# A change to a kernel

A Trainium2 kernel in Tile. Each change is traced through the code before it is run; then its result is given, and at the end why.

## The inputs

From the reference program:

~~~python
kernel_name = 'mk_conv_seq_d2_conv_nchw64_a5f704'
~~~

The reference program's inputs, by name, type and shape:

~~~text
x: float32 [8, 64, 64, 64]
L0_conv_wq: float32 [64, 64]
L0_conv_bq: float32 [64]
L0_conv_wk: float32 [64, 64]
L0_conv_bk: float32 [64]
L0_conv_wv: float32 [64, 64]
L0_conv_bv: float32 [64]
L1_conv_move1: float32 [1, 64, 1, 1]
L1_conv_w1: float32 [64, 64, 1, 1]
L1_conv_cb1: float32 [64]
L1_conv_gamma1: float32 [64]
L1_conv_beta1: float32 [64]
L1_conv_rm1: float32 [64]
L1_conv_rv1: float32 [64]
L1_conv_move3: float32 [1, 64, 1, 1]
L1_conv_w3: float32 [64, 64, 3, 3]
L1_conv_cb3: float32 [64]
L1_conv_gamma3: float32 [64]
L1_conv_beta3: float32 [64]
L1_conv_rm3: float32 [64]
L1_conv_rv3: float32 [64]
L1_conv_move5: float32 [1, 64, 1, 1]
L1_conv_w5: float32 [64, 64, 5, 5]
L1_conv_cb5: float32 [64]
L1_conv_gamma5: float32 [64]
L1_conv_beta5: float32 [64]
L1_conv_rm5: float32 [64]
L1_conv_rv5: float32 [64]
L1_conv_gw: float32 [64, 16]
L1_conv_gb: float32 [64]
~~~

## The kernel

This version passes the check below. Lines that stand in the diff are not repeated here, as marked.

~~~python
from contextlib import ExitStack
import concourse.bass as bass
import concourse.tile as tile
from concourse import mybir
from concourse._compat import with_exitstack
from concourse.masks import make_identity
F32 = mybir.dt.float32
BF16 = mybir.dt.bfloat16
I32 = mybir.dt.int32
AF = mybir.ActivationFunctionType
ALU = mybir.AluOpType
AX = mybir.AxisListType
PSUM = bass.MemoryType.PSUM
P = 128
C = 64
HH = 64
N = HH * HH
KS = (1, 3, 5)
QB = 512
NQ = N // QB
NK = N // P
# ... lines 22 to 30 stand in the diff
    of = out.rearrange("b c h w -> (b c) (h w)")
    img = [slice(0, C), slice(C, P)]
    cp = ctx.enter_context(tc.tile_pool(name="const", bufs=1))
# ... lines 34 to 40 stand in the diff
    ps_m = ctx.enter_context(tc.tile_pool(name="ps_m", bufs=2, space=PSUM))
    def m_tile(name):
        return ps_m.tile([P, QB], F32, tag="m", name=name)
    def load_x(name, rows):
        xt = xp.tile([P, N], F32, tag="x", name=f"x_{name}")
# ... lines 46 to 219 stand in the diff
            for h in range(2):
                for b in range(2):
                    nc.tensor.matmul(
                        ps[img[h], b, :],
                        self.x[img[b], bass.ds(j * P + h * H, H)],
                        self.q[qb][img[b], :],
                        start=True,
                        stop=neg is None,
                    )
            if neg is not None:
                for b in range(2):
                    nc.tensor.matmul(ps[:, b, :], ones[img[b], :], neg[img[b], :], start=False, stop=True)
            e = ep.tile([P, 2, QB], F32, tag="e", name=f"e_{self.name}_{qb}_{j}")
            nc.scalar.activation(e, ps, AF.Exp, scale=1.0 / 8.0)
            return e
        def weighted(self, qb, j, e):
            if j == 0:
                self.acc[qb] = ps_a.tile([P, 2, QB], F32, tag="acc", name=f"acc_{self.name}_{qb}")
            for b in range(2):
                for h in range(2):
                    nc.tensor.matmul(
                        self.acc[qb][img[b], h, :],
                        self.v[img[h], j, img[b]],
                        e[img[h], b, :],
                        start=(j == 0),
                        stop=(j == NK - 1),
                    )
        def summed(self, qb, j, e):
# ... lines 248 to 262 stand in the diff
            for b in range(2):
                nc.tensor.matmul(self.sums_p[img[b], :], ones[:, 0:C], es[:, b, :], start=True, stop=True)
        def reciprocals(self, qb, part):
            if part == 0:
# ... lines 267 to 319 stand in the diff
                nc.scalar.activation(self.s[qb], self.z[0], AF.Identity, bias=shift, scale=scale[:, 0:1])
                if qb == 0:
                    self.gap = self.tile(sm, "gap", 0, (P, NQ))
                return
            gap = dict(accum_out=self.gap[:, qb : qb + 1]) if n == 2 else {}
# ... lines 325 to 335 stand in the diff
            nc.vector.reciprocal(self.gt, self.gt)
        def store(self, qb, rows):
            s = self.s.pop(qb)
            nc.vector.scalar_tensor_tensor(s, s, self.gt, self.x2.pop(qb), ALU.mult, ALU.add)
            nc.sync.dma_start(out=of[rows, bass.ts(qb, QB)], in_=s)
    def rows_of(pr):
        return slice(pr * P, (pr + 1) * P)
# ... lines 343 to 417 stand in the diff
            at = plan(g)
            p = pairs[pr]
            for j in range(NK):
                new = (p, qb, j, p.scores(qb, j))
                if pending is not None:
                    pending[0].weighted(*pending[1:])
                    pending[0].summed(*pending[1:])
                for f, a in at.pop(j, ()):
                    f(*a)
                pending = new
# ... lines 428 to 450 stand in the diff
    nc.vector.tensor_scalar(nb_, nb_, 0.0, None, ALU.is_equal)
    pb = m_tile("pb")
    nc.tensor.matmul(pb[:, 0:1], ones, nb_, start=True, stop=True)
    good = sm.tile([P, 1], I32, tag="good", name="good")
    nc.vector.tensor_copy(good, pb[:, 0:1])
    n_good = nc.values_load(good[0:1, 0:1])
    with tc.If(n_good < P):
        neg = sm.tile([P, QB], F32, tag="neg", bufs=1, name="neg")
        nc.vector.memset(neg, 0.0)
        with tc.For_i(0, n_pairs * P, P) as row:
            rows = bass.ds(row, P)
# ... lines 462 to 482 stand in the diff
                for h in range(QB // P):
                    part = sm.tile([P, 2, NQ], F32, tag="part", name=f"part_{qb}_{h}")
                    for kb_ in range(NQ):
                        ps = ps_s.tile([P, 2, QB], F32, tag="s", name=f"px_{qb}_{h}_{kb_}")
                        for b in range(2):
                            nc.tensor.matmul(
                                ps[:, b, :],
                                p.q[qb][img[b], bass.ts(h, P)],
                                p.x[img[b], bass.ts(kb_, QB)],
                                start=True,
                                stop=True,
                            )
                        nc.vector.tensor_reduce(part[:, :, kb_], ps, AX.X, ALU.max)
                    nm = sm.tile([P, 2], F32, tag="nmx", name=f"nmx_{qb}_{h}")
                    nc.vector.tensor_reduce(nm, part, AX.X, ALU.max, negate=True)
                    pn = m_tile(f"pn_{qb}_{h}")
                    for b in range(2):
                        nc.tensor.matmul(
                            pn[C * b : C * b + 1, 0:P], nm[:, b : b + 1], ident, start=True, stop=True
                        )
                        nc.vector.tensor_copy(
                            neg[C * b : C * b + 1, bass.ts(h, P)], pn[C * b : C * b + 1, 0:P]
                        )
                for j in range(NK):
                    e = p.scores(qb, j, neg)
                    p.weighted(qb, j, e)
                    p.summed(qb, j, e)
                p.weighted_out(qb)
# ... lines 511 to 525 stand in the diff
def kernel(**inputs):
    import numpy as np
    import concourse.bacc as bacc
    from concourse.bass_utils import run_bass_kernel_spmd
    def twice(w):
        a, b = w.shape
        z = np.zeros((2 * a, 2 * b), w.dtype)
        z[:a, :b] = w
        z[a:, b:] = w
        return z
    def conv(name):
        return np.asarray(inputs["L1_conv_" + name])
    lin = {n: np.asarray(inputs["L0_conv_" + n]) for n in ("wq", "wk", "wv", "bq", "bv")}
    groups = 4
    cg = C // groups
    order = np.arange(C).reshape(cg, groups).T.reshape(C)
    gw, gb = conv("gw"), conv("gb")
    gate_w = np.zeros((C, C), gw.dtype)
    for new, old in enumerate(order):
        g = old // cg
        gate_w[g * cg : (g + 1) * cg, new] = gw[old]
# ... lines 547 to 552 stand in the diff
        "wk": twice(lin["wk"]),
        "wv": twice(lin["wv"].T),
        "vecs": np.concatenate([vecs, vecs], axis=0),
# ... lines 556 to 561 stand in the diff
    nc = bacc.Bacc("TRN2", target_bir_lowering=False, num_devices=1)
    args = [
        nc.dram_tensor(n, a.shape, mybir.dt.from_np(a.dtype), kind="ExternalInput").ap()
        for n, a in arrays.items()
    ]
    res = nc.dram_tensor("out", arrays["in_x"].shape, F32, kind="ExternalOutput").ap()
    with tile.TileContext(nc) as tc:
        conv_seq_kernel(tc, *args, res)
    r = run_bass_kernel_spmd(nc, [arrays], core_ids=[0])
    return r.results[0]["out"]
~~~

## The check

Each version is built for the chip and then run in the instruction-level simulator with its race detector on. The run must end, and the outputs must be finite and agree with the reference within bounds. A version can fail by a data race, a semaphore race, a deadlock, NaN or inf, wrong values, a read of memory that it has not written, or a refusal by the build. The simulator fills memory that was never written with NaN and refuses most reads of bytes that still belong to an earlier tile. Tile gives a tile its slot at its first write; tiles of one tag take their slots in the order in which the code first writes them, while other ready work may be reordered; a deadlock over slots is found when the kernel is built.

## Change 1, to the kernel above

~~~diff
--- before.py
+++ after.py
@@ -22,9 +22,11 @@
 ROWS = QB // HH
 H = C
 BN_EPS = 1e-5
+TAPS = [[(r, m) for r in range(k) for m in range((k + 1) // 2)] for k in KS]
+N_PAIRS = sum(len(t) for t in TAPS)
 LOW, HIGH = 1e-20, 1e20
 @with_exitstack
-def conv_seq_kernel(ctx, tc, x, wq, wk, wv, vecs, w1, w3, w5, gw, out):
+def conv_seq_kernel(ctx, tc, x, wq, wk, wv, vecs, w1, w3, w5, wt2, gw, out):
     nc = tc.nc
     n_pairs = x.shape[0] * x.shape[1] // P
     xf = x.rearrange("b c h w -> (b c) (h w)")
@@ -34,7 +36,7 @@
     xp = ctx.enter_context(tc.tile_pool(name="xp", bufs=2))
     bp = ctx.enter_context(tc.tile_pool(name="blocks", bufs=10))
     ep = ctx.enter_context(tc.tile_pool(name="ep", bufs=4))
-    fp = ctx.enter_context(tc.tile_pool(name="fp", bufs=2))
+    fp = ctx.enter_context(tc.tile_pool(name="fp", bufs=1))
     sm = ctx.enter_context(tc.tile_pool(name="small", bufs=2))
     ps_s = ctx.enter_context(tc.tile_pool(name="ps_s", bufs=2, space=PSUM))
     ps_a = ctx.enter_context(tc.tile_pool(name="ps_a", bufs=1, space=PSUM))
@@ -46,174 +48,239 @@
         for c in range(4):
             nc.sync.dma_start(out=xt[:, bass.ts(c, N // 4)], in_=xf[rows, bass.ts(c, N // 4)])
         return xt
-    xt = load_x("0", slice(0, P))
     wq_s = cp.tile([P, P], F32, tag="wq", name="wq_s")
     wk_s = cp.tile([P, P], F32, tag="wk", name="wk_s")
     wv_s = cp.tile([P, P], F32, tag="wv", name="wv_s")
     gw_s = cp.tile([P, P], F32, tag="gw", name="gw_s")
     vec = cp.tile([P, 21], F32, tag="vec", name="vec")
-    for t, src in ((wq_s, wq), (wk_s, wk), (wv_s, wv), (vec, vecs), (gw_s, gw)):
+    for t, src in ((wq_s, wq), (wk_s, wk), (vec, vecs), (wv_s, wv)):
         nc.scalar.dma_start(out=t, in_=src)
+    w_all = xp.tile([P, 35 * C], F32, tag="x", name="w_all")
+    w_two = xp.tile([P, N_PAIRS, 2, C], F32, tag="v", name="w_two")
+    xt = load_x("0", slice(0, P))
+    taps = [slice(0, C), slice(C, 10 * C), slice(10 * C, 35 * C)]
+    for n in (2, 1, 0):
+        for h in range(2):
+            nc.sync.dma_start(
+                out=w_all[img[h], taps[n]], in_=(w1, w3, w5)[n].rearrange("o i a b -> o (i a b)")
+            )
+    nc.sync.dma_start(out=w_two, in_=wt2)
+    nc.sync.dma_start(out=gw_s, in_=gw)
     move, cb, gamma = vec[:, 0:3], vec[:, 3:6], vec[:, 6:9]
     beta, rm, rv = vec[:, 9:12], vec[:, 12:15], vec[:, 15:18]
     bq_s, bv_s, gb_s = vec[:, 18:19], vec[:, 19:20], vec[:, 20:21]
+    ones = cp.tile([P, P], F32, tag="ones", name="ones")
+    nc.vector.memset(ones, 1.0)
     ident = cp.tile([P, P], F32, tag="ident", name="ident")
     make_identity(nc, ident)
-    ident_b = cp.tile([P, P], BF16, tag="identb", name="ident_b")
-    nc.vector.tensor_copy(ident_b, ident)
-    ones = cp.tile([P, P], F32, tag="ones", name="ones")
-    nc.vector.memset(ones, 1.0)
-    mm = cp.tile([P, P], F32, tag="mm", name="mm")
-    t = m_tile("mm_p")
-    nc.tensor.matmul(t[:, 0:P], wq_s, wk_s, start=True, stop=True)
-    nc.tensor.matmul(t[:, P : P + 1], wk_s, bq_s, start=True, stop=True)
-    nc.vector.tensor_copy(mm, t[:, 0:P])
-    kb = cp.tile([P, 1], F32, tag="kb", name="kb")
-    nc.vector.tensor_copy(kb, t[:, P : P + 1])
-    bv2 = cp.tile([P, 1], F32, tag="bv2", name="bv2")
-    nc.vector.tensor_scalar(bv2, bv_s, 2.0, None, ALU.mult)
-    ngb = cp.tile([P, 1], F32, tag="ngb", name="ngb")
-    nc.vector.tensor_scalar(ngb, gb_s, -1.0, None, ALU.mult)
     wu = cp.tile([P, P], F32, tag="wu", name="wu")
     nc.gpsimd.memset(wu, 0.0)
     bad = cp.tile([P, QB], F32, tag="bad", name="bad")
     nc.gpsimd.memset(bad, 0.0)
+    wt = [cp.tile([P, len(tp), 2, C], BF16, tag=f"wt{n}", name=f"wt{n}") for n, tp in enumerate(TAPS)]
+    for t in wt:
+        nc.gpsimd.memset(t, 0.0)
     pads = [k // 2 for k in KS]
     sy = [None] + [
         cp.tile([P, 2, HH + k - 1, HH + k - 1], BF16, tag=f"s{k}", name=f"s{k}") for k in KS[1:]
     ]
     for t in sy[1:]:
         nc.gpsimd.memset(t, 0.0)
-    wt = []
+    mm = cp.tile([P, P], F32, tag="mm", name="mm")
+    kb = cp.tile([P, 1], F32, tag="kb", name="kb")
+    bv2 = cp.tile([P, 1], F32, tag="bv2", name="bv2")
+    ngb = cp.tile([P, 1], F32, tag="ngb", name="ngb")
+    inv = cp.tile([P, 3], F32, tag="inv", name="inv")
+    def projections():
+        t = m_tile("mm_p")
+        nc.tensor.matmul(t[:, 0:P], wq_s, wk_s, start=True, stop=True)
+        nc.tensor.matmul(t[:, P : P + 1], wk_s, bq_s, start=True, stop=True)
+        nc.vector.tensor_copy(mm, t[:, 0:P])
+        nc.vector.tensor_copy(kb, t[:, P : P + 1])
+        nc.vector.tensor_scalar(bv2, bv_s, 2.0, None, ALU.mult)
+        nc.vector.tensor_scalar(ngb, gb_s, -1.0, None, ALU.mult)
+        nc.vector.tensor_scalar(inv, rv, BN_EPS, None, ALU.add)
+        nc.scalar.activation(inv, inv, AF.Sqrt)
     sf = cp.tile([P, 3], F32, tag="sf", name="sf")
-    taps = [slice(0, C), slice(C, 10 * C), slice(10 * C, 35 * C)]
-    w_all = xp.tile([P, 35 * C], F32, tag="v", name="w_all")
-    sg_all = xp.tile([C, 35 * C], BF16, tag="x", name="sg_all")
-    for n, (k, w) in enumerate(zip(KS, (w1, w3, w5))):
-        kk = k * k
-        ws, sg = w_all[:, taps[n]], sg_all[:, taps[n]].rearrange("p (k c) -> p k c", c=C)
-        for h in range(2):
-            nc.scalar.dma_start(out=ws[img[h]], in_=w.rearrange("o i a b -> o (i a b)"))
-        nm = sm.tile([P, 1], F32, tag="nm", name=f"nm{k}")
-        nc.vector.tensor_reduce(nm, ws, AX.X, ALU.add, negate=True)
-        nc.vector.tensor_scalar(nm, nm, 1.0 / (C * kk), None, ALU.mult)
-        nc.vector.tensor_reduce(sf[:, n : n + 1], ws, AX.X, ALU.add, apply_absolute_value=True)
-        nc.vector.tensor_scalar(sf[:, n : n + 1], sf[:, n : n + 1], 1.0 / (C * kk), None, ALU.mult)
-        nc.scalar.activation(
-            sg, ws[0:C].rearrange("p (c k) -> p k c", k=kk), AF.Sign, bias=nm[0:C]
+    nm = cp.tile([P, 3], F32, tag="nm", name="nm")
+    def weight_mean(n):
+        one = slice(n, n + 1)
+        nc.vector.tensor_reduce(nm[:, one], w_all[:, taps[n]], AX.X, ALU.add, negate=True)
+        nc.vector.tensor_scalar(nm[:, one], nm[:, one], 1.0 / (C * KS[n] ** 2), None, ALU.mult)
+    def weight_scale(n):
+        one = slice(n, n + 1)
+        nc.vector.tensor_reduce(
+            sf[:, one], w_all[:, taps[n]], AX.X, ALU.add, apply_absolute_value=True
         )
-        pairs = [(r, m) for r in range(k) for m in range((k + 1) // 2)]
-        wn = cp.tile([P, len(pairs), 2, C], BF16, tag=f"wt{k}", name=f"wt{k}")
-        nc.gpsimd.memset(wn, 0.0)
-        wt.append(wn)
-        for i0 in range(0, len(pairs), 4):
-            some = pairs[i0 : i0 + 4]
-            pt = m_tile(f"pt{k}_{i0}")
-            ptv = pt.rearrange("p (i b c) -> p i b c", b=2, c=C)
-            for i, (r, m) in enumerate(some):
-                for b in range(2):
-                    for s in range(2):
-                        if 2 * m + s < k:
-                            half = img[b if s == 0 else 1 - b]
-                            nc.tensor.matmul(
-                                ptv[half, i, b, :],
-                                sg[:, r * k + 2 * m + s, :],
-                                ident_b[0:C, 0:C],
-                                start=True,
-                                stop=True,
-                            )
-            for i, (r, m) in enumerate(some):
-                for b in range(2):
-                    halves = slice(0, P) if 2 * m + 1 < k else img[b]
-                    nc.vector.tensor_copy(wn[halves, i0 + i, b, :], ptv[halves, i, b, :])
-    inv = cp.tile([P, 3], F32, tag="inv", name="inv")
-    nc.vector.tensor_scalar(inv, rv, BN_EPS, None, ALU.add)
-    nc.scalar.activation(inv, inv, AF.Sqrt)
-    nc.vector.reciprocal(inv, inv)
-    nc.vector.tensor_tensor(inv, inv, gamma, ALU.mult)
+        nc.vector.tensor_scalar(sf[:, one], sf[:, one], 1.0 / (C * KS[n] ** 2), None, ALU.mult)
     scale = cp.tile([P, 3], F32, tag="scale", name="scale")
-    nc.vector.tensor_tensor(scale, inv, sf, ALU.mult)
     sh3 = cp.tile([P, 3], F32, tag="sh3", name="sh3")
-    nc.vector.tensor_tensor(sh3, cb, rm, ALU.subtract)
-    nc.vector.tensor_tensor(sh3, sh3, inv, ALU.mult)
-    nc.vector.tensor_tensor(sh3, sh3, beta, ALU.add)
     shift = cp.tile([P, 1], F32, tag="shift", name="shift")
-    nc.vector.tensor_reduce(shift, sh3, AX.X, ALU.add)
+    def norms():
+        nc.vector.reciprocal(inv, inv)
+        nc.vector.tensor_tensor(inv, inv, gamma, ALU.mult)
+        nc.vector.tensor_tensor(scale, inv, sf, ALU.mult)
+        nc.vector.tensor_tensor(sh3, cb, rm, ALU.subtract)
+        nc.vector.tensor_tensor(sh3, sh3, inv, ALU.mult)
+        nc.vector.tensor_tensor(sh3, sh3, beta, ALU.add)
+        nc.vector.tensor_reduce(shift, sh3, AX.X, ALU.add)
+    first_of = [0, len(TAPS[0]), len(TAPS[0]) + len(TAPS[1]), N_PAIRS]
+    diag = cp.tile([C, 3, C], F32, tag="diag", name="diag")
+    nmb = cp.tile([P, 3, C], F32, tag="nmb", name="nmb")
+    def mean_rows():
+        for n in range(3):
+            nc.vector.tensor_scalar(diag[:, n, :], ident[0:C, 0:C], nm[0:C, n : n + 1], None, ALU.mult)
+    def mean_rows_out():
+        pm = m_tile("nmb_p")
+        nc.tensor.matmul(
+            pm[:, 0 : 3 * C], ones[0:C, :], diag.rearrange("p n c -> p (n c)"), start=True, stop=True
+        )
+        nc.vector.tensor_copy(nmb, pm[:, 0 : 3 * C].rearrange("p (n c) -> p n c", c=C))
+    def centre(n):
+        ws = w_two[:, first_of[n] : first_of[n + 1]].rearrange("p t b c -> p (t b) c")
+        nc.vector.tensor_tensor(
+            ws, ws, nmb[:, n : n + 1, :].broadcast_to([P, 2 * len(TAPS[n]), C]), ALU.add
+        )
+    def weight_signs(n):
+        k, h = KS[n], KS[n] // 2
+        ws = w_two[:, first_of[n] : first_of[n + 1]].rearrange("p (r m) b c -> p r m b c", r=k)
+        wn = wt[n].rearrange("p (r m) b c -> p r m b c", r=k)
+        if h:
+            nc.scalar.activation(
+                wn[:, :, 0:h].rearrange("p r m b c -> p r (m b c)"),
+                ws[:, :, 0:h].rearrange("p r m b c -> p r (m b c)"),
+                AF.Sign,
+            )
+        for b in range(2):
+            nc.scalar.activation(wn[img[b], :, h, b, :], ws[img[b], :, h, b, :], AF.Sign)
     class Pair:
         def __init__(self, name, xt):
             self.name, self.x = name, xt
-            self.v = xp.tile([P, NK, P], F32, tag="v", name=f"v_{name}")
             self.xs = sm.tile([P, 4], F32, tag="xs", name=f"xs_{name}")
             self.q, self.x2, self.s, self.y1, self.z, self.acc = {}, {}, {}, {}, {}, {}
-            self.es, self.r, self.eu = {}, {}, {}
+            self.es, self.r = {}, {}
         def tile(self, pool, tag, i, shape=(P, QB), dtype=F32):
             return pool.tile(list(shape), dtype, tag=tag, name=f"{tag}_{self.name}_{i}")
         def mean_part(self, c):
             nc.vector.tensor_reduce(self.xs[:, c : c + 1], self.x[:, bass.ts(c, N // 4)], AX.X, ALU.add)
-        def means(self):
-            xm = self.xm = self.tile(sm, "xm", 0, (P, 1))
-            nc.vector.tensor_reduce(xm, self.xs, AX.X, ALU.add)
-            nc.vector.tensor_scalar(xm, xm, 1.0 / N, None, ALU.mult)
-            pm = m_tile(f"pm_{self.name}")
-            nc.tensor.matmul(pm[:, 0:1], mm, xm, start=True, stop=True)
+        def mean_scores(self):
+            self.pm = m_tile(f"pm_{self.name}")
+            for c in range(4):
+                nc.tensor.matmul(
+                    self.pm[:, 0:1], mm, self.xs[:, c : c + 1], start=(c == 0), stop=(c == 3)
+                )
+        def mean_scores_out(self):
             self.mx = self.tile(sm, "mx", 0, (P, 1))
-            nc.vector.tensor_copy(self.mx, pm[:, 0:1])
-        def unary_weights(self):
+            nc.vector.tensor_scalar(self.mx, self.pm[:, 0:1], 1.0 / N, None, ALU.mult)
+        def value_weights(self):
+            self.v = self.tile(xp, "v", 0, (P, NK, P))
+            wx = self.wx = self.tile(sm, "wx", 0, (P, C + 1))
+            for b in range(2):
+                nc.vector.tensor_copy(wx[img[b], 0:C], wv_s[img[b], img[b]])
+            nc.vector.tensor_tensor(wx[:, C : C + 1], self.mx, kb, ALU.add)
+        def values(self, g, unary=True):
+            pv = ps_s.tile([P, 2, QB], F32, tag="s", name=f"pv_{self.name}_{g}")
+            w = C + 1
+            for i in range(4):
+                for h in range(2):
+                    for b in range(2):
+                        nc.tensor.matmul(
+                            pv[img[h], b, i * w : (i + 1) * w],
+                            self.x[img[b], bass.ds((4 * g + i) * P + h * H, H)],
+                            self.wx[img[b], :],
+                            start=True,
+                            stop=True,
+                        )
+            pvv = pv[:, :, 0 : 4 * w].rearrange("p b (t c) -> p b t c", c=w)
+            nc.scalar.copy(
+                self.v[:, 4 * g : 4 * g + 4, :].rearrange("p t (b c) -> p b t c", b=2),
+                pvv[:, :, :, 0:C],
+            )
+            if unary:
+                if g == 0:
+                    self.eu = self.tile(sm, "eu", 0, (P, 2, NK))
+                nc.scalar.activation(
+                    self.eu[:, :, 4 * g : 4 * g + 4], pvv[:, :, :, C], AF.Exp
+                )
+        def unary_part(self, g):
+            t = self.tile(sm, "cl", g)
+            tv = t.rearrange("p (t b c) -> p b t c", b=2, c=C)
+            nc.vector.tensor_tensor(
+                tv,
+                self.v[:, 4 * g : 4 * g + 4, :].rearrange("p t (b c) -> p b t c", b=2),
+                self.eu[:, :, 4 * g : 4 * g + 4].unsqueeze(3).broadcast_to([P, 2, 4, C]),
+                ALU.mult,
+            )
+            if g == 0:
+                self.vu = t
+            else:
+                if g == 1:
+                    old, self.vu = self.vu, self.tile(fp, "vu", 0)
+                else:
+                    old = self.vu
+                nc.vector.tensor_tensor(self.vu, old, t, ALU.add)
+        def unary_sum(self):
+            su = self.tile(sm, "su2", 0, (P, 2))
+            nc.vector.tensor_reduce(su, self.eu, AX.X, ALU.add)
+            self.eub = self.tile(sm, "cl", "s")[:, 0:P]
+            for b in range(2):
+                nc.vector.tensor_scalar(self.eub[:, img[b]], ones[:, 0:C], su[:, b : b + 1], None, ALU.mult)
+        def unary_end(self):
+            po = self.po = m_tile(f"po_{self.name}")
+            for t in range(4):
+                nc.tensor.matmul(
+                    po[:, 0:1], self.vu[:, bass.ts(t, P)], ones[:, 0:1], start=(t == 0), stop=(t == 3)
+                )
+            nc.tensor.matmul(po[:, 1:2], self.eub, ones[:, 0:1], start=True, stop=True)
+        def unary_out(self):
+            su = self.tile(sm, "su", 0, (P, 1))
+            nc.vector.reciprocal(su, self.po[:, 1:2])
+            self.check(su, 1)
+            self.ou = self.tile(sm, "ou", 0, (P, 1))
+            nc.vector.scalar_tensor_tensor(self.ou, self.po[:, 0:1], su, bv2, ALU.mult, ALU.add)
+        def shifted_unary(self):
             u = self.tile(sm, "u", 0, (P, 1))
             nc.vector.tensor_tensor(u, self.mx, kb, ALU.add)
             for b in range(2):
                 nc.vector.tensor_scalar(wu[img[b], img[b]], ones[img[b], 0:C], u[img[b]], None, ALU.mult)
-            self.us = self.tile(sm, "us", 0, (P, NQ))
-            self.ux = self.tile(sm, "ux", 0, (P, NQ))
-        def unary_logits(self, nb):
-            pu = m_tile(f"pu_{self.name}_{nb}")
-            nc.tensor.matmul(pu, wu, self.x[:, bass.ts(nb, QB)], start=True, stop=True)
-            self.pu = pu
-            return pu
-        def unary_exp(self, nb, bias=0.0):
-            self.eu[nb] = self.tile(fp, "eu", nb)
-            nc.scalar.activation(
-                self.eu[nb], self.pu, AF.Exp, bias=bias, accum_out=self.us[:, nb : nb + 1]
-            )
-        def unary_sum(self, nb):
-            junk = self.tile(fp, "junk", nb)
-            nc.vector.scalar_tensor_tensor(
-                junk, self.eu.pop(nb), 1.0, self.x[:, bass.ts(nb, QB)], ALU.mult, ALU.mult,
-                accum_out=self.ux[:, nb : nb + 1],
-            )
-        def unary_end(self, checked):
-            su = self.tile(sm, "su", 0, (P, 1))
+            us = self.tile(sm, "us", 0, (P, NQ))
+            ux = self.tile(sm, "ux", 0, (P, NQ))
+            um = self.tile(sm, "um", 0, (P, NQ))
+            def logits(nb, again):
+                pu = m_tile(f"pu_{self.name}_{nb}_{again}")
+                nc.tensor.matmul(pu, wu, self.x[:, bass.ts(nb, QB)], start=True, stop=True)
+                return pu
+            for nb in range(NQ):
+                nc.vector.tensor_reduce(um[:, nb : nb + 1], logits(nb, 0), AX.X, ALU.max)
+            top = self.tile(sm, "top", 0, (P, 1))
+            nc.vector.tensor_reduce(top, um, AX.X, ALU.max, negate=True)
+            for nb in range(NQ):
+                one = slice(nb, nb + 1)
+                eu = self.tile(sm, "cl", f"e{nb}")
+                nc.scalar.activation(eu, logits(nb, 1), AF.Exp, bias=top, accum_out=us[:, one])
+                nc.vector.scalar_tensor_tensor(
+                    eu, eu, 1.0, self.x[:, bass.ts(nb, QB)], ALU.mult, ALU.mult, accum_out=ux[:, one]
+                )
+            su = self.tile(sm, "su", 1, (P, 1))
             xu = self.tile(sm, "xu", 0, (P, 1))
-            nc.vector.tensor_reduce(su, self.us, AX.X, ALU.add)
-            nc.vector.tensor_reduce(xu, self.ux, AX.X, ALU.add)
+            nc.vector.tensor_reduce(su, us, AX.X, ALU.add)
+            nc.vector.tensor_reduce(xu, ux, AX.X, ALU.add)
             nc.vector.reciprocal(su, su)
             nc.vector.tensor_tensor(xu, xu, su, ALU.mult)
-            if checked:
-                self.check(su, 1)
-            po = m_tile(f"po_{self.name}")
+            po = m_tile(f"pw_{self.name}")
             nc.tensor.matmul(po[:, 0:1], wv_s, xu, start=True, stop=True)
             self.ou = self.tile(sm, "ou", 0, (P, 1))
             nc.vector.tensor_tensor(self.ou, po[:, 0:1], bv2, ALU.add)
         def check(self, r, w):
-            cl = fp.tile([P, QB], F32, tag="cl", name="cl")
+            cl = fp.tile([P, QB], F32, tag="ck", bufs=1, name="ck")
             nc.gpsimd.tensor_scalar(cl[:, 0:w], r, HIGH, LOW, ALU.min, ALU.max)
             nc.gpsimd.tensor_tensor(cl[:, 0:w], r, cl[:, 0:w], ALU.subtract)
             nc.gpsimd.tensor_tensor(bad[:, 0:w], bad[:, 0:w], cl[:, 0:w], ALU.add)
-        def values(self, g):
-            self.pv = m_tile(f"pv_{self.name}_{g}")
-            for i in range(4):
-                nc.tensor.matmul(
-                    self.pv[:, bass.ts(i, P)], self.x[:, bass.ts(4 * g + i, P)], wv_s, start=True, stop=True
-                )
-        def values_out(self, g):
-            nc.scalar.copy(
-                self.v[:, 4 * g : 4 * g + 4, :], self.pv.rearrange("p (t c) -> p t c", c=P)
-            )
         def queries(self, qb):
             self.pq = m_tile(f"pq_{self.name}_{qb}")
             nc.tensor.matmul(self.pq, mm, self.x[:, bass.ts(qb, QB)], start=True, stop=True)
         def queries_out(self, qb):
-            self.q[qb] = self.tile(fp, "q", qb)
+            self.q[qb] = self.tile(sm, "q", qb)
             nc.vector.tensor_scalar(self.q[qb], self.pq, self.mx, None, ALU.subtract)
         def scores(self, qb, j, neg=None):
             ps = ps_s.tile([P, 2, QB], F32, tag="s", name=f"ps_{self.name}_{qb}_{j}")
@@ -248,15 +315,14 @@
             if j == 0:
                 self.first = e
             elif j == 1:
-                self.es[qb] = self.tile(fp, "es", qb, (P, 2, QB))
+                self.es[qb] = self.tile(sm, "es", qb, (P, 2, QB))
                 nc.vector.tensor_tensor(self.es[qb], self.first, e, ALU.add)
             else:
                 nc.vector.tensor_tensor(self.es[qb], self.es[qb], e, ALU.add)
         def weighted_out(self, qb):
             acc = self.acc[qb]
-            self.acc[qb] = self.tile(fp, "o", qb)
-            nc.scalar.copy(self.acc[qb], acc[:, 0, :])
-            nc.vector.tensor_tensor(self.acc[qb], acc[:, 1, :], self.acc[qb], ALU.add)
+            self.acc[qb] = self.tile(fp, "o", qb, (P, 2, QB))
+            nc.scalar.copy(self.acc[qb], acc)
         def sums(self, qb):
             self.sums_p = m_tile(f"su_{self.name}_{qb}")
             es = self.es.pop(qb)
@@ -267,53 +333,57 @@
                 self.r[qb] = self.tile(fp, "r", qb)
             c = bass.ts(part, P)
             nc.vector.reciprocal(self.r[qb][:, c], self.sums_p[:, c])
-        def finish(self, qb, checked):
-            if checked:
-                self.check(self.r[qb], QB)
-            x2 = self.x2[qb] = self.tile(bp, "x2", qb)
-            nc.vector.tensor_tensor(x2, self.acc.pop(qb), self.r.pop(qb), ALU.mult)
+        def added(self, qb):
+            self.x2[qb] = self.tile(bp, "x2", qb)
+            nc.vector.tensor_tensor(self.x2[qb], self.acc[qb][:, 0, :], self.acc[qb][:, 1, :], ALU.add)
+        def finish(self, qb, cols=slice(0, QB)):
+            x2 = self.x2[qb][:, cols]
+            nc.vector.tensor_tensor(x2, x2, self.r[qb][:, cols], ALU.mult)
             nc.vector.scalar_tensor_tensor(
-                x2, x2, self.ou, self.x[:, bass.ts(qb, QB)], ALU.add, ALU.add
+                x2, x2, self.ou, self.x[:, bass.ts(qb, QB)][:, cols], ALU.add, ALU.add
             )
+        def check_block(self, qb):
+            self.check(self.r[qb], QB)
         def signs(self, qb):
-            self.y1[qb] = sm.tile([P, QB], BF16, tag="y1", bufs=3, name=f"y1_{self.name}_{qb}")
+            self.y1[qb] = sm.tile([P, QB], BF16, tag="y1", bufs=4, name=f"y1_{self.name}_{qb}")
             nc.scalar.activation(self.y1[qb], self.x2[qb], AF.Sign, bias=move[:, 0:1])
-        def signs_wide(self, qb, n):
+        def signs_wide(self, qb, n, r0=0, r1=ROWS):
             pad, w = pads[n], HH + KS[n] - 1
-            rows = slice(qb * ROWS + pad, (qb + 1) * ROWS + pad)
+            rows = slice(qb * ROWS + r0 + pad, qb * ROWS + r1 + pad)
             flat = sy[n].rearrange("p b h w -> p b (h w)")
             a, z = rows.start * w, rows.stop * w
             for b in range(2):
                 nc.scalar.activation(
                     sy[n][img[b], b, rows, pad : pad + HH],
-                    self.x2[qb][img[b]].rearrange("p (h w) -> p h w", w=HH),
+                    self.x2[qb][img[b], r0 * HH : r1 * HH].rearrange("p (h w) -> p h w", w=HH),
                     AF.Sign,
                     bias=move[img[b], n : n + 1],
                 )
             for b in range(2):
                 nc.sync.dma_start(out=flat[img[1 - b], b, a - 1 : z - 1], in_=flat[img[b], b, a:z])
-        def conv(self, qb, n, part=0, parts=1):
-            k = KS[n]
-            if part == 0:
-                self.z[n] = m_tile(f"z{n}_{self.name}_{qb}")
-            if k == 1:
+        def conv(self, qb, n, z):
+            self.z[n] = z
+            for b in range(2):
+                if n == 0:
+                    nc.tensor.matmul(z[img[b], :], wt[0][:, 0, b, :], self.y1[qb], start=True, stop=True)
+            if n == 0:
+                return
+            for i, (r, m) in enumerate(TAPS[n]):
                 for b in range(2):
                     nc.tensor.matmul(
-                        self.z[n][img[b], :], wt[0][:, 0, b, :], self.y1[qb], start=True, stop=True
-                    )
-                return
-            taps = [(r, m) for r in range(k) for m in range((k + 1) // 2)]
-            each = len(taps) // parts
-            for i in range(part * each, (part + 1) * each):
-                r, m = taps[i]
-                for b in range(2):
-                    nc.tensor.matmul(
-                        self.z[n][img[b], :].rearrange("p (h w) -> p h w", w=HH),
+                        z[img[b], :].rearrange("p (h w) -> p h w", w=HH),
                         wt[n][:, i, b, :],
                         sy[n][:, b, bass.ds(qb * ROWS + r, ROWS), 2 * m : 2 * m + HH],
                         start=(i == 0),
-                        stop=(i == len(taps) - 1),
+                        stop=(i == len(TAPS[n]) - 1),
                     )
+        def convs(self, qb, pool, tag):
+            self.conv(qb, 0, m_tile(f"z0_{self.name}_{qb}"))
+            z = pool.tile([P, 2, QB], F32, tag=tag, name=f"z_{self.name}_{qb}")
+            self.conv(qb, 1, z[:, 0, :])
+            self.conv(qb, 2, z[:, 1, :])
+            for n in range(3):
+                self.conv_out(qb, n)
         def conv_out(self, qb, n):
             if n == 0:
                 self.s[qb] = self.tile(bp, "sb", qb)
@@ -325,11 +395,12 @@
             nc.vector.scalar_tensor_tensor(
                 self.s[qb], self.z[n], scale[:, n : n + 1], self.s[qb], ALU.mult, ALU.add, **gap
             )
+        def gate_mean(self):
+            self.ga = self.tile(sm, "ga", 0, (P, 1))
+            nc.vector.tensor_reduce(self.ga, self.gap, AX.X, ALU.add)
         def gate(self):
-            g = self.tile(sm, "g", 0, (P, 1))
-            nc.vector.tensor_reduce(g, self.gap, AX.X, ALU.add)
             pg = m_tile(f"pg_{self.name}")
-            nc.tensor.matmul(pg[:, 0:1], gw_s, g, start=True, stop=True)
+            nc.tensor.matmul(pg[:, 0:1], gw_s, self.ga, start=True, stop=True)
             self.gt = self.tile(sm, "gt", 0, (P, 1))
             nc.scalar.activation(self.gt, pg[:, 0:1], AF.Exp, bias=ngb, scale=-1.0 / N)
             nc.vector.tensor_scalar(self.gt, self.gt, 1.0, None, ALU.add)
@@ -343,75 +414,85 @@
     def attend(pairs):
         pending = None
         n_blocks = n_pairs * NQ
+        def block(g):
+            return pairs[g // NQ], g % NQ
         def plan(g):
             at = {}
             def put(i, f, *a):
                 at.setdefault(i, []).append((f, a))
             pr, qb = divmod(g, NQ)
-            me = pairs[pr] if pr < n_pairs else None
-            if 1 <= g <= n_blocks:
-                p, b = pairs[(g - 1) // NQ], (g - 1) % NQ
-                put(1, p.weighted_out, b)
-                put(2, p.sums, b)
+            def nx():
+                return pairs[pr + 1]
+            if g >= 1:
+                p, b = block(g - 1)
+                put(0, p.weighted_out, b)
+            if qb == 3 and pr >= 1:
+                put(0, pairs[pr - 1].gate)
+            if qb == 4 and pr + 1 < n_pairs:
+                put(0, lambda: nx().mean_scores())
+                put(0, lambda: nx().mean_scores_out())
+                put(1, lambda: nx().value_weights())
+            if qb == 0 and pr >= 1 or g == 1:
+                put(0, pairs[g // NQ].unary_end)
+                put(2, pairs[g // NQ].unary_out)
+            if g == 2:
+                put(0, mean_rows_out)
+            if g + 1 < n_blocks:
+                if qb < NQ - 1:
+                    put(0, pairs[pr].queries, qb + 1)
+                    put(0, pairs[pr].queries_out, qb + 1)
+                else:
+                    put(0, lambda: nx().queries(0))
+                    put(0, lambda: nx().queries_out(0))
+            if g >= 3:
+                put(0, block(g - 3)[0].convs, block(g - 3)[1], ps_a, "acc")
+            if g >= 1:
+                put(0, p.sums, b)
                 for part in range(4):
                     put(3 + part, p.reciprocals, b, part)
-                put(7, p.finish, b, True)
+                put(7, p.added, b)
+                put(8, p.finish, b)
+                put(8, p.check_block, b)
                 put(9, p.signs, b)
                 put(10, p.signs_wide, b, 1)
-                put(11, p.signs_wide, b, 2)
-            if g >= 2:
-                p, b = pairs[(g - 2) // NQ], (g - 2) % NQ
-                put(16, p.conv, b, 0)
-                put(18, p.conv_out, b, 0)
-                put(18, p.conv, b, 1)
-                put(21, p.conv_out, b, 1)
-                for part in range(3):
-                    put(20 + 2 * part, p.conv, b, 2, part, 3)
-                put(26, p.conv_out, b, 2)
-                if b == NQ - 1:
-                    put(28, p.gate)
-            if qb == 2 and 1 <= pr < n_pairs:
+                put(12, p.signs_wide, b, 2)
+            if qb == 2 and pr >= 1:
+                put(20, pairs[pr - 1].gate_mean)
+            if qb == 3 and pr >= 1:
                 for i in range(NQ):
-                    put(1 + 3 * i, pairs[pr - 1].store, i, rows_of(pr - 1))
-            if me is None:
-                return at
-            if g + 1 < n_blocks:
-                p, b = pairs[(g + 1) // NQ], (g + 1) % NQ
-                if p is not None:
-                    put(26, p.queries, b)
-                    put(29, p.queries_out, b)
-                else:
-                    put(26, lambda: pairs[pr + 1].queries(0))
-                    put(29, lambda: pairs[pr + 1].queries_out(0))
-            if pr == 0 and qb == 0:
-                put(0, me.unary_weights)
-                for nb in range(NQ):
-                    put(2 + 3 * nb, me.unary_logits, nb)
-                    put(2 + 3 * nb, me.unary_exp, nb)
-                    put(4 + 3 * nb, me.unary_sum, nb)
-                put(30, me.unary_end, True)
-            elif qb == 0:
-                put(14, me.unary_end, True)
+                    put(3 + 3 * i, pairs[pr - 1].store, i, rows_of(pr - 1))
+            if g == 0:
+                for i in range(NQ):
+                    put(max(4 * i - 1, 0), pairs[0].values, i)
+                    put(4 * i + 1, pairs[0].unary_part, i)
+                put(31, pairs[0].unary_sum)
+                for i, n in enumerate((2, 1, 0)):
+                    put(8 + 8 * i, weight_mean, n)
+                    put(12 + 8 * i, weight_scale, n)
+            if g == 1:
+                put(10, norms)
+                put(11, mean_rows)
+            if g == 2:
+                for n in range(3):
+                    put(12 + 5 * n, centre, n)
+                    put(14 + 5 * n, weight_signs, n)
             if pr + 1 < n_pairs:
-                def nx():
-                    return pairs[pr + 1]
-                if qb == 1:
+                if qb == 2:
                     def begin():
                         pairs[pr + 1] = Pair(str(pr + 1), load_x(str(pr + 1), rows_of(pr + 1)))
-                    put(0, begin)
+                    put(1, begin)
                 if qb == 3:
                     for c in range(4):
-                        put(13 + 4 * c, lambda c=c: nx().mean_part(c))
-                    put(28, lambda: nx().means())
-                    put(30, lambda: nx().unary_weights())
+                        put(14 + 4 * c, lambda c=c: nx().mean_part(c))
                 if qb >= 4:
                     for h in range(2):
-                        nb = 2 * (qb - 4) + h
-                        put(8 + 6 * h, lambda nb=nb: nx().unary_logits(nb))
-                        put(8 + 6 * h, lambda nb=nb: nx().unary_exp(nb))
-                        put(12 + 6 * h, lambda nb=nb: nx().unary_sum(nb))
-                        put(28 + 2 * h, lambda nb=nb: nx().values(nb))
-                        put(29 + 2 * h, lambda nb=nb: nx().values_out(nb))
+                        i = 2 * (qb - 4) + h
+                        put(14 + 8 * h, lambda i=i: nx().values(i))
+                        put(17 + 8 * h, lambda i=i: nx().unary_part(i))
+                    if qb == NQ - 1:
+                        put(28, lambda: nx().unary_sum())
+            if g == n_blocks - 1:
+                put(24, lambda: pairs[-1].convs(NQ - 3, ps_s, "s"))
             return at
         for g in range(n_blocks):
             pr, qb = divmod(g, NQ)
@@ -428,23 +509,35 @@
             assert not at, at.keys()
         pending[0].weighted(*pending[1:])
         pending[0].summed(*pending[1:])
-        for g in range(n_blocks, n_blocks + 2):
-            at = plan(g)
-            for i in sorted(at):
-                for f, a in at[i]:
-                    f(*a)
+        p, b = pairs[-1], NQ - 1
+        p.weighted_out(b)
+        p.sums(b)
+        p.added(b)
+        half = ROWS // 2
+        for h in range(2):
+            for part in (2 * h, 2 * h + 1):
+                p.reciprocals(b, part)
+            p.finish(b, bass.ts(h, QB // 2))
+            for n in (2, 1):
+                p.signs_wide(b, n, h * half, (h + 1) * half)
+        p.signs(b)
+        p.check_block(b)
+        p.convs(b - 1, ps_a, "acc")
+        p.convs(b, ps_s, "s")
+        p.gate_mean()
+        p.gate()
         for i in range(NQ):
-            pairs[-1].store(i, rows_of(n_pairs - 1))
+            p.store(i, rows_of(n_pairs - 1))
     with tc.manual_schedule():
+        projections()
         first = Pair("0", xt)
         for c in range(4):
             first.mean_part(c)
-        first.means()
+        first.mean_scores()
+        first.mean_scores_out()
         first.queries(0)
         first.queries_out(0)
-        for g in range(NQ):
-            first.values(g)
-            first.values_out(g)
+        first.value_weights()
         attend([first] + [None] * (n_pairs - 1))
     nb_ = sm.tile([P, 1], F32, tag="nb", name="nb")
     nc.vector.tensor_reduce(nb_, bad, AX.X, ALU.add, apply_absolute_value=True)
@@ -462,21 +555,12 @@
             p = Pair("g", load_x("g", rows))
             for c in range(4):
                 p.mean_part(c)
-            p.means()
-            p.unary_weights()
-            um = sm.tile([P, NQ], F32, tag="um", name="um")
-            for nb in range(NQ):
-                nc.vector.tensor_reduce(um[:, nb : nb + 1], p.unary_logits(nb), AX.X, ALU.max)
-            top = sm.tile([P, 1], F32, tag="top", name="top")
-            nc.vector.tensor_reduce(top, um, AX.X, ALU.max, negate=True)
-            for nb in range(NQ):
-                p.unary_logits(nb)
-                p.unary_exp(nb, bias=top)
-                p.unary_sum(nb)
-            p.unary_end(False)
+            p.mean_scores()
+            p.mean_scores_out()
+            p.value_weights()
+            p.shifted_unary()
             for g in range(NQ):
-                p.values(g)
-                p.values_out(g)
+                p.values(g, unary=False)
             for qb in range(NQ):
                 p.queries(qb)
                 p.queries_out(qb)
@@ -511,15 +595,15 @@
                 p.sums(qb)
                 for part in range(4):
                     p.reciprocals(qb, part)
-                p.finish(qb, False)
+                p.added(qb)
+                p.finish(qb)
             for qb in range(NQ):
                 for n in (1, 2):
                     p.signs_wide(qb, n)
             for qb in range(NQ):
                 p.signs(qb)
-                for n in range(3):
-                    p.conv(qb, n)
-                    p.conv_out(qb, n)
+                p.convs(qb, ps_a, "acc")
+            p.gate_mean()
             p.gate()
             for qb in range(NQ):
                 p.store(qb, rows)
@@ -547,6 +631,17 @@
     cols = [conv(f"{n}{k}").reshape(C) for n in ("move", "cb", "gamma", "beta", "rm", "rv") for k in KS]
     cols += [lin["bq"], lin["bv"], gb[order]]
     vecs = np.stack(cols, axis=1)
+    taps2 = np.zeros((2, C, N_PAIRS, 2, C), lin["wq"].dtype)
+    t = 0
+    for n, k in enumerate(KS):
+        w = conv(f"w{k}").transpose(2, 3, 1, 0)
+        for r, m in TAPS[n]:
+            for b in range(2):
+                for s in range(2):
+                    if 2 * m + s < k:
+                        taps2[s ^ b, :, t, b] = w[r, 2 * m + s]
+            t += 1
+    taps2 = taps2.reshape(P, N_PAIRS, 2, C)
     arrays = {
         "x": np.asarray(inputs["x"]),
         "wq": twice(lin["wq"]),
@@ -556,6 +651,7 @@
         "w1": conv("w1"),
         "w3": conv("w3"),
         "w5": conv("w5"),
+        "wt2": taps2,
         "gw": twice(gate_w),
     }
     arrays = {f"in_{n}": np.ascontiguousarray(a) for n, a in arrays.items()}
~~~

### Trace

1. Hunks in order.
 - Header: `TAPS`, `N_PAIRS` = 1+6+15 = 22, new input `wt2`.
 - Pools: `fp` goes to bufs=1.
 - Setup: `w_all` moves to tag "x", new `w_two` in tag "v". Weight means, scales and signs become deferred functions, and `ident_b` and the PE sign transposes go.
 - `Pair`: `v` is allocated late. `values` writes tag "s" PSUM with an extra logit column. The new unary path uses "cl", "vu", "eu" and `po`.
 - `weighted_out` copies both banks, `added` is split off, and `convs` uses "acc" or "s".
 - `plan`, the tail, the fallback and the host `taps2` are rescheduled or added.

2. Host layout against the kernel. `conv_seq_kernel` takes `w5, wt2, gw`, and the dict inserts "wt2" between "w5" and "gw", so the arguments line up. `taps2[s ^ b, :, t, b] = w[r, 2m+s]` with w as [r, col, in, out]. The removed code used `half = img[b if s == 0 else 1 - b]` and produced [in, out]. Both agree.

3. Do padded zeros become ±1? `centre` adds the negative mean to every entry, the padding included. For m < h both s are valid, since 2m+1 < k. For m = h only s=0 exists, and `wn[img[b], :, h, b, :]` writes half b only. The other half keeps the gpsimd memset zero. For k=1, h=0 and only the second form runs.

4. Mean broadcast. `diag[o,n,o']` = ident·nm[o]; ones[0:C] as stationary gives nm[o'] on all 128 partitions. It is 192 columns, within one bank. The broadcast shape [P, 2·len, C] equals `ws` after "(t b)".

5. Producers before readers. `weight_mean` runs at g=0 steps 8, 16, 24 and `weight_scale` at 12, 20, 28. `norms` is at g=1 step 10, `mean_rows` at 11, `mean_rows_out` at g=2 step 0. `centre` is at g=2 steps 12, 17, 22 and signs at 14, 19, 24. The first `convs` is at g=3 step 0, so `wt`, `scale` and `shift` are all written earlier.

6. Slots of xp (2 per tag). Tag "x": `w_all`, x_0, then x_1 at g=2 step 1; `w_all` was last read at g=0 step 28. Tag "v": `w_two` (22·2·64·4 = 11264 B), v_0, then v_1 first written at g=4 step 14; `w_two` was last read at g=2 step 24. Each release precedes the next write in program order.

7. Values ahead of use in block 0. `values(i)` is at step max(4i-1, 0) and writes v[4i..4i+3]. `weighted(4i)` is issued in iteration 4i+1. For i=0: step 0 against iteration 1. For i=4: step 15 against 17. For i=7: step 27 against 29.

8. PSUM layout of `pv`. Four groups of 65 fp32 columns = 260 ≤ 512, per bank b. Could two row tiles write one bank? Row tile `img[b]` writes only bank b, so the row-tile collision named in the Trainium skill's PSUM page does not arise. Each write is a completed start/stop group on its own columns and quadrants, so clearing bits loses nothing.

9. Unary arithmetic. Column C holds x·(mx+kb), and `eu` is its exp, [P,2,4] per call. `unary_part` multiplies v by `eu` with three free dims (2,4,64) on each operand. `vu` sums eight parts; four matmuls against ones reduce keys and tiles to (b c). `eub` gives the denominator per b. `ou` = numerator/denominator + bv2, the same quantity as wvᵀ(xu) + bv2. The second start comes after the column-0 group ended.

10. "cl" has 2 slots. Part 0 becomes `vu`, part 1 takes the second, and their sum goes to fp "vu"; both are then free. `eub` is allocated after part 7 and read at the next block's step 0. No other "cl" write falls between.

11. Tag "m" with 2 slots is the tightest place. At g=1 step 0 `unary_end` writes `po`, whose reader `unary_out` is at step 2. Then `queries` writes `pq`, `queries_out` reads it, and `sums` needs a third tile. Would `sums` have to wait for `po`? If so, PE would block before scores(1), while `summed(1)` on VectorE precedes `unary_out` and needs exp of scores(1): a cycle. Slots are however taken from a free pool, and `pq` is released by `queries_out`, which is issued before `sums`. So `su_` takes that slot. The same applies at qb=0 with g≥8: `po` holds one, and `pq`, `z0`, `su_` follow through the other, each read before the next. `po` frees at step 2 and sums at step 6. The closing fact is the free-pool assignment; fixed rotation would break it.

12. "acc" has one slot of 2 banks. At step 0 the last `weighted` of g-1 is already issued, then `weighted_out` copies it. `convs` fills z[:,0] and z[:,1] and `conv_out` reads them. The next acc is first written in iteration 1. Order is consistent with no cycle. "s" tiles are each read by ScalarE or VectorE instructions issued right after them.

13. Conv inputs. Block b runs at g=b+3 and needs `signs_wide(b+1)`, issued at g=b+2 steps 10 and 12. For pair change: block 7 reads padded rows 56..67 at g=10, while pair 1 block 0 wrote rows 2..9 at g=9. Disjoint. The last pair: block 5 at step 24 after block 6's signs at 12; blocks 6 and 7 in the tail after both halves of `signs_wide`. `y1` needs about three live tiles of 4.

14. bp has 10 slots per tag. x2: eight of pair 0 plus blocks 0 and 1 of pair 1 fill ten. The eleventh is written at g=11 step 7, while store 0 ran at step 3. "sb" reaches nine at g=11 step 0. Gate: the last gap column at g=10 step 0, `gate_mean` at step 20, gate at g=11 step 0.

15. Tail halves. `finish(b, ts(h,256))` uses reciprocal parts 2h and 2h+1; four rows × 64 = 256 match. The shifted DMA of the first half ends at z-1, where the second starts.

16. Space in bytes:
 - const about 49632
 - xp 65536
 - bp 40960
 - ep 16384
 - fp 2048+2048+4096+2048 = 10240
 - small: q 4096, es 8192, cl 4096, y1 4096, neg 2048, the rest about 2300, giving about 24830

 The total is about 207580 against about 208 KiB usable, and it closes by about 5.2 KB. PSUM is 2+4+2 = 8 banks.

17. Fallback. `value_weights` allocates `v` before `values(g, unary=False)`; `shifted_unary` sets `ou` before `finish`; all `signs_wide` precede `convs`, and each `signs(qb)` precedes its own `convs(qb)`. `wu` off-diagonals stay zero from the memset.

18. Weighing. No certain fault was found. The riskiest place is `po` held across `queries` and `sums` on the two-slot "m" tag. It closes because `queries_out` frees the other slot before `sums`. The forecast is a pass, with a slot deadlock as the main residual.

Verdict before the run: it passes the check (chance of passing: 79 in 100).

### Result

The version passed the check. It also gave the right result on a Trainium2 chip.

## Why change 1 passed

A near version deadlocked:

~~~text
DeadlockException: Deadlock detected!
Tile x2_1_2_5688 (needed by I-5689, InstTensorTensor from kernel.py::338) is waiting for a slot of tag 'x2' of pool 'blocks' (bufs=10); all of that tag's slots are held by x2_0_0_816, x2_0_1_1246, x2_0_2_1725, x2_0_3_2207, x2_0_4_2719, x2_0_5_3230, x2_0_6_3741, x2_0_7_4271, x2_1_0_4745, x2_1_1_5212.
Tile e_1_3_6_5737 (needed by I-5738, InstActivation from kernel.py::300) is waiting for a slot of tag 'e' of pool 'ep' (bufs=4); all of that tag's slots are held by e_1_3_2_5680, e_1_3_3_5695, e_1_3_4_5709, e_1_3_5_5724.
If the tiles on a line above must be live at the same time, raise bufs= for their tag or give some of them another tag.
[cut]
~~~

From that version to this one:

~~~diff
--- before.py
+++ after.py
@@ -157,5 +157,4 @@
         def __init__(self, name, xt):
             self.name, self.x = name, xt
-            self.v = xp.tile([P, NK, P], F32, tag="v", name=f"v_{name}")
             self.xs = sm.tile([P, 4], F32, tag="xs", name=f"xs_{name}")
             self.q, self.x2, self.s, self.y1, self.z, self.acc = {}, {}, {}, {}, {}, {}
@@ -175,4 +174,5 @@
             nc.vector.tensor_scalar(self.mx, self.pm[:, 0:1], 1.0 / N, None, ALU.mult)
         def value_weights(self):
+            self.v = self.tile(xp, "v", 0, (P, NK, P))
             wx = self.wx = self.tile(sm, "wx", 0, (P, C + 1))
             for b in range(2):
@@ -449,8 +449,8 @@
             if g >= 1:
                 put(0, p.sums, b)
-                put(2, p.added, b)
                 for part in range(4):
                     put(3 + part, p.reciprocals, b, part)
-                put(7, p.finish, b)
+                put(7, p.added, b)
+                put(8, p.finish, b)
                 put(8, p.check_block, b)
                 put(9, p.signs, b)
@@ -461,5 +461,5 @@
             if qb == 3 and pr >= 1:
                 for i in range(NQ):
-                    put(4 + 3 * i, pairs[pr - 1].store, i, rows_of(pr - 1))
+                    put(3 + 3 * i, pairs[pr - 1].store, i, rows_of(pr - 1))
             if g == 0:
                 for i in range(NQ):
@@ -478,5 +478,5 @@
                     put(14 + 5 * n, weight_signs, n)
             if pr + 1 < n_pairs:
-                if qb == 1:
+                if qb == 2:
                     def begin():
                         pairs[pr + 1] = Pair(str(pr + 1), load_x(str(pr + 1), rows_of(pr + 1)))
~~~

The place most likely to break is tag `x2` in pool `blocks`, with ten slots. Pair 0 holds eight and blocks 0 and 1 of pair 1 hold two. The eleventh, `x2_1_2`, is first written by `added` in block g=11. The slot it needs, that of `x2_0_0`, becomes free only after `store(0)` has read it with `self.x2.pop(qb)`.

In the near version `put(2, p.added, b)` preceded `put(4 + 3 * i, pairs[pr - 1].store, ...)`. Both issue VectorE instructions, and the add waited for a later instruction on its own queue. The message says this: I-5689 needs `x2_1_2_5688`, and all ten holders are `x2_0_0` to `x2_1_1`. The `e` line follows from it. `summed` for `e_1_3_2` is VectorE work behind the blocked add, so four `e` tiles stay held and `e_1_3_6_5737` gets none.

Here `put(3 + 3 * i, ... store ...)` with i=0 is step 3 and `put(7, p.added, b)` is step 7. Moving `added` to 7 would already order them with the store at 4 (not run). `gate` is at step 0 of the same block, so the store has its factor.

The rule comes from code and message: a tile's first write must not precede, in an engine's issue order, the read that frees its slot.

The trace in hindsight. Step 14 decided it: eight plus two fill ten, the eleventh is written at g=11 step 7, and store 0 is at step 3. Step 18 still named the "m" tag as the riskiest place, while the near version fell on `x2`.

One count is wrong. Step 13 says "`y1` needs about three live tiles of 4". `signs(b)` is at g=b+1 step 9 and `convs` of b at g=b+3 step 0, so two are live, in the tail as well.

The space sum recounts to about 207580 bytes. Step 11 rested on free-pool slot assignment; the pass settles that the build finds no cycle there. Its remark on fixed rotation is not run.

To carry over. When a software-pipelined schedule moves a tile's first write or its last reader, count the live tiles of that tag at the pair change, and check that the freeing read is issued before the first write that exceeds `bufs`.
